# A change to a kernel

A Trainium2 kernel in raw Bass. Each change is traced through the code before it is run; then its result is given, and at the end why.

## The inputs

From the reference program:

~~~python
kernel_name = 'mk_macaron_d1_jaxref_r8_de7a00'
~~~

The reference program's inputs, by name, type and shape:

~~~text
L0_attn_x: float32 [8, 256, 128]
L0_attn_w_q: float32 [128, 128]
L0_attn_w_k: float32 [128, 128]
L0_attn_w_v: float32 [128, 128]
L0_attn_w_o: float32 [128, 128]
L0_ffn_Wg: float32 [128, 8]
L0_ffn_bg: float32 [8]
L0_ffn_W1: float32 [8, 128, 512]
L0_ffn_b1: float32 [8, 512]
L0_ffn_W2: float32 [8, 512, 128]
L0_ffn_b2: float32 [8, 128]
L0_ffn_gamma: float32 [128]
L0_ffn_beta: float32 [128]
~~~

## The kernel

This version passes the check below. Parts that the changes do not touch are left out, as marked.

~~~python
from contextlib import ExitStack
import concourse.bass as bass
import numpy as np
from concourse import mybir
F32 = mybir.dt.float32
F32R = mybir.dt.float32r
U32 = mybir.dt.uint32
ALU = mybir.AluOpType
ACT = mybir.ActivationFunctionType
AX = mybir.AxisListType
P = 128
BATCH, SEQ, D = 8, 256, 128
HEADS, HD = 16, 8
EXPERTS, HID = 8, 512
LN_EPS = 1e-5
TOKENS = BATCH * SEQ
TILES = TOKENS // P
GROUP = 512
GROUPS = TOKENS // GROUP
GT = GROUP // P
CH = HID // P
BT = SEQ // P
HG = 4
SLOT = P // HG
TU = 16
SU = 8
SCALE = HD ** -0.5
SMALL = 9
M0, M1 = 6, 7
class Steps:
    def __init__(self, base):
        self.base, self.n = base, 0
    def up(self):
        self.n += 1
        return 1
# ... lines 36 to 43 stand in the diff
            return ctx.enter_context(nc.sbuf_tensor(name, shape, dt))
        def sem(name):
            return ctx.enter_context(nc.semaphore(name))
        ps = ctx.enter_context(nc.psum_tensor("ps", [P, 8, 512], F32))
        gate_rows = nc.dram_tensor("gate_rows", [2 * GROUPS, EXPERTS, GROUP], F32, kind="Internal").ap()
        x_tok = sb("x_tok", [P, TILES, D])
# ... lines 50 to 53 left out
        ident = sb("ident", [P, P])
# ... lines 55 to 62 left out
        wa_hi = sb("wa_hi", [P, 6, P], F32R)
        wa_lo = sb("wa_lo", [P, 6, P], F32R)
        sel_r = sb("sel_r", [P, 4, HG, P], F32R)
# ... lines 66 to 100 left out
        prob = stage[:, :].rearrange("p (u n) -> p u n", u=TU)
        qk4 = ring_hi[:, :].rearrange("p (s g m n) -> p s g m n", s=2, g=HG, m=2)
        ax_hi = x_hi[:, 0:512].rearrange("p (s n) -> p s n", s=2)
        ax_lo = x_lo[:, 0:512].rearrange("p (s n) -> p s n", s=2)
        rot_hi = x_hi[:, 512:1536].rearrange("p (s m n) -> p s m n", s=2, m=2)
        rot_lo = x_lo[:, 512:1536].rearrange("p (s m n) -> p s m n", s=2, m=2)
        qs4 = ring_lo[:, 1024:2048].rearrange("p (g n) -> p g n", g=HG)
        shift = ring_lo[:, 2048:3072]
        shift_v = shift.rearrange("p (t h c) -> p t h c", t=BT, h=HEADS)
        yt_hi = ring_lo[:, 3072:3328]
        yt_lo = ring_lo[:, 3328:3584]
        t_cos = bcast[:, 0:512].rearrange("p (m n) -> p m n", m=2)
        t_sin = bcast[:, 512:1024].rearrange("p (m n) -> p m n", m=2)
        rot = bcast[:, 1024:1536].rearrange("p (m n) -> p m n", m=2)
        y4 = bcast[:, 1536:2560].rearrange("p (g n) -> p g n", g=HG)
        y_tok = bcast[:, 2560:2816].rearrange("p (t n) -> p t n", t=BT)
        v4 = ring_g[:, :].rearrange("p (s t h c) -> p s t h c", s=2, t=BT, h=HEADS)
# ... lines 118 to 130 left out
        gt_filled, gt_copied, gt_stored, base_filled = (
            sem("gt_filled"), sem("gt_copied"), sem("gt_stored"), sem("base_filled"))
# ... lines 133 to 139 left out
        qk_filled, cos_done, qks_filled, sin_done, rot_ready = (
            sem("qk_filled"), sem("cos_done"), sem("qks_filled"), sem("sin_done"), sem("rot_ready"))
        v_filled, v_ready, sel_filled, qk4_ready = sem("v_filled"), sem("v_ready"), sem("sel_filled"), sem("qk4_ready")
        s_filled, max_done, shift_ready = sem("s_filled"), sem("max_done"), sem("shift_ready")
        qs_filled, qs_ready = sem("qs_filled"), sem("qs_ready")
        t_filled, exp_done = sem("t_filled"), sem("exp_done")
        pv_filled, y4_ready, yq_filled, y_ready = sem("pv_filled"), sem("y4_ready"), sem("yq_filled"), sem("y_ready")
        yt_filled, ythi_done, yt_ready, o_filled, att_done = (
            sem("yt_filled"), sem("ythi_done"), sem("yt_ready"), sem("o_filled"), sem("att_done"))
        stored = sem("stored")
        block = ctx.enter_context(nc.Block())
        def tiles(g, n=GT):
            return bass.ds(g * n, n)
        @block.sync
        def _(sp):
# ... lines 155 to 162 left out
            def store_x(g):
                sp.wait_ge(x_done, GROUPS + g + 1)
                sp.dma_start(out[tiles(g), :, :].rearrange("t p d -> p t d"),
                             x_tok[:, tiles(g), :]).then_inc(stored, 16)
# ... lines 167 to 208 left out
        def _(gp):
# ... lines 210 to 226 left out
            def low_rotated(b, p):
                gp.wait_ge(rot_hi_done, b + 1)
                gp.tensor_tensor(rot_lo[:, p, :, :], rot, rot_hi[:, p, :, :].bitcast(F32),
                                 ALU.subtract).then_inc(rot_ready, 1)
# ... lines 231 to 296 left out
        def _(pe):
            def pass3(out_ap, wh, wl, vh, vl, start=True, stop=True):
                pe.matmul(out_ap, wh, vh, start=start, stop=False)
                pe.matmul(out_ap, wh, vl, start=False, stop=False)
                return pe.matmul(out_ap, wl, vh, start=False, stop=stop)
            def transpose_x(n, bank=M0):
                pe.wait_ge(ln_done, n + 1)
                for t in range(GT):
                    mm = pe.transpose(ps[:, bank, t * P:(t + 1) * P], xn[:, t, :], ident[:, :])
                mm.then_inc(xt_filled, 1)
            def router(n, bank=M1):
                pe.wait_ge(xt_copied, n + 1)
                for t in range(GT):
                    mm = pe.matmul(ps[:, bank, t * EXPERTS:(t + 1) * EXPERTS], x_t[:, t * P:(t + 1) * P],
                                   wg_sb[:, :], start=True, stop=True)
                mm.then_inc(logits_filled, 1)
            def transpose_gates(n, bank=M1):
                pe.wait_ge(gates_ready, n + 1)
                for t in range(GT):
                    mm = pe.transpose(ps[0:EXPERTS, bank, t * P:(t + 1) * P], gates[:, t, :], ident[:, :])
                mm.then_inc(gt_filled, 1)
            def base(n, g):
# ... lines 319 to 322 left out
                pe.matmul(ps[:, M0, :], ident_r[:, :], x_lo[:, cols], start=False, stop=True).then_inc(base_filled, 1)
# ... lines 324 to 336 left out
            def down(n, e):
# ... lines 338 to 340 left out
                for c in range(CH):
                    pe.wait_ge(lo_done, s * CH + c + 1)
                    w = slice(c * P, (c + 1) * P)
                    mm = pass3(ps[:, 4 + e % 2, :], w_hi[:, 1, e, w], w_lo[:, 1, e, w],
                               g_hi[:, e % 2, c, :], g_lo[:, e % 2, c, :], c == 0, c == CH - 1)
                mm.then_inc(down_filled, 1)
            def transpose_out(n, bank=M1):
                pe.wait_ge(acc_done, EXPERTS * (n + 1))
                for t in range(GT):
                    mm = pe.transpose(ps[:, bank, t * P:(t + 1) * P], acc[:, t * P:(t + 1) * P], ident[:, :])
                mm.then_inc(tail_filled, 1)
            def a_transpose_x(b):
                pe.wait_ge(a_ln_done, b + 1)
# ... lines 354 to 387 stand in the diff
                    down(n, e)
                    if e == 0 and not (isinstance(g, int) and g == 0):
                        transpose_out(n - 1)
                    if e == 4 and not last:
                        transpose_x(n + 1)
                    if e + 2 < EXPERTS:
                        up(n, g, e + 2, first)
# ... lines 395 to 407 left out
            def first_head():
                transpose_x(0)
                pe.wait_ge(small_loaded, 16 * SMALL)
                router(0)
# ... lines 412 to 415 left out
            def second_head():
                pe.wait_ge(gt_copied, GROUPS + 1)
# ... lines 418 to 489 stand in the diff
                    mm = pe.transpose(ps[:, M1 - t, g * P:(g + 1) * P], y4[:, g, t * P:(t + 1) * P], ident[:, :])
                mm.then_inc(yq_filled, 1)
# ... lines 492 to 618 stand in the diff
                    batch(2 * i + 2, 0)
# ... lines 620 to 627 stand in the diff
                project_out(BATCH - 1)
            pe.wait_ge(eye_loaded, 16)
            pe.wait_ge(eye_split, 1)
            first_head()
            body(0, 0, first=True)
            with pe.Fori(1, GROUPS - 1) as g:
# ... lines 634 to 642 left out
        def _(act):
            def copy_x(n, g, bank=M0):
                act.wait_ge(xt_filled, n + 1)
                act.activation(x_t[:, :], ps[:, bank, :], ACT.Copy)
                act.activation(x_hi[:, bass.ds(g * GROUP, GROUP)], ps[:, bank, :], ACT.Copy).then_inc(xt_copied, 1)
            def copy_gates(n, bank=M1):
                act.wait_ge(gt_filled, n + 1)
                if not (isinstance(n, int) and n == 0):
                    act.wait_ge(gt_stored, 16 * n)
                act.activation(gates_t[:, :], ps[0:EXPERTS, bank, :], ACT.Copy).then_inc(gt_copied, 1)
# ... lines 653 to 663 left out
            def a_copy_x(b, p):
                act.wait_ge(a_xt_filled, b + 1)
                act.activation(ax_hi[:, p, :], ps[:, M1, 0:SEQ], ACT.Copy).then_inc(a_xhi_done, 1)
            def body(phase, g, last=False):
                n = phase * GROUPS + g
                for e in range(EXPERTS):
# ... lines 670 to 673 left out
                    if not last:
                        if e == 3:
                            copy_x(n + 1, g + 1)
                        if e == 6:
# ... lines 678 to 750 stand in the diff
                    batch(2 * i + 2, 0)
                batch(5, 1)
                batch(6, 0, project_next=False)
                batch(7, 1, place_next=False, project_next=False)
                copy_weighed(BATCH - 1, 1)
                copy_y(BATCH - 1)
            act.wait_ge(consts_set, 3)
            act.activation(rden[:, 0:GT], neg_half, ACT.Gelu)
            act.wait_ge(small_loaded, 16 * SMALL)
            copy_x(0, 0)
            gelu(0, 0)
            copy_gates(0)
            gelu(0, 1)
# ... lines 764 to 770 stand in the diff
            gelu(GROUPS, 1)
            body(1, 0)
# ... lines 773 to 776 left out
        def _(vec):
# ... lines 778 to 796 left out
            def norm_in(g, n, stats_part=True, apply_part=True):
                if stats_part:
                    norm_stats(lambda t: x_tile(g, t, GT), GT, pre_norm, n)
                if apply_part:
                    norm_apply(lambda t: xn[:, t, :], lambda t: x_tile(g, t, GT), GT, pre_norm, n)\
                        .then_inc(ln_done, 1)
            def low_x(n, g, bank=M0):
                vec.wait_ge(xt_copied, n + 1)
                cols = bass.ds(g * GROUP, GROUP)
                vec.tensor_tensor(x_lo[:, cols], ps[:, bank, :], x_hi[:, cols].bitcast(F32),
                                  ALU.subtract).then_inc(xlo_done, 1)
            def gating(n, first_part=True, second_part=True, bank=M1):
                iota_b = iota_sb[:, :].unsqueeze(1).broadcast_to([P, GT, EXPERTS])
                if first_part:
                    at = Steps(n * GATE_STEPS)
                    vec.wait_ge(logits_filled, n + 1)
                    vec.tensor_tensor(logits[:, :, :], ps[:, bank, 0:GT * EXPERTS].rearrange("p (t e) -> p t e", t=GT),
                                      bg_sb[:, :].unsqueeze(1).broadcast_to([P, GT, EXPERTS]),
                                      ALU.add).then_inc(gate_steps, at.up())
                    vec.wait_ge(gate_steps, at.now())
# ... lines 817 to 819 left out
                    op.then_inc(gate_steps, at.up())
                    vec.wait_ge(gate_steps, at.now())
                    vec.tensor_tensor(gap, top[:, :, 1], top[:, :, 0], ALU.subtract).then_inc(gap_ready, 1)
                    for t in range(GT):
                        op = vec.max_index(top_at[:, t, :], top[:, t, :], logits[:, t, :])
                    op.then_inc(gate_steps, at.up())
                    vec.wait_ge(gate_steps, at.now())
                    vec.tensor_copy(top_f[:, :, :], top_at[:, :, 0:2]).then_inc(gate_steps, at.up())
                    vec.wait_ge(gate_steps, at.now())
# ... lines 829 to 832 left out
                if second_part:
                    at = Steps(n * GATE_STEPS + 4)
                    vec.wait_ge(e2_ready, n + 1)
                    vec.tensor_scalar(share2[:, :], e2, 1.0, None, ALU.add).then_inc(gate_steps, at.up())
                    vec.wait_ge(gate_steps, at.now())
                    vec.reciprocal(share1, share2[:, :]).then_inc(gate_steps, at.up())
                    vec.wait_ge(gate_steps, at.now())
                    vec.tensor_tensor(share2[:, :], e2, share1, ALU.mult).then_inc(gate_steps, at.up())
                    vec.tensor_tensor(pick1[:, :, :], pick1[:, :, :],
                                      share1.unsqueeze(2).broadcast_to([P, GT, EXPERTS]), ALU.mult)
                    vec.wait_ge(gate_steps, at.now())
                    vec.tensor_tensor(gates[:, :, :], gates[:, :, :],
                                      share2[:, :].unsqueeze(2).broadcast_to([P, GT, EXPERTS]),
                                      ALU.mult).then_inc(gate_steps, at.up())
                    vec.wait_ge(gate_steps, at.now())
                    vec.tensor_tensor(gates[:, :, :], gates[:, :, :], pick1[:, :, :], ALU.add).then_inc(gates_ready, 1)
                    assert 4 + at.n == GATE_STEPS
            def scale_out(n, e):
# ... lines 851 to 857 left out
                if e == 0:
# ... lines 859 to 862 left out
                    vec.tensor_tensor(acc[:, :], ps[:, M0, :], tmp[:, 0, :], ALU.add).then_inc(acc_done, 1)
            def low_g(n, e):
                s = n * EXPERTS + e
                for c in range(CH):
                    vec.wait_ge(gelu_done, s * CH + c + 1)
                    vec.tensor_tensor(g_lo[:, e % 2, c, :], g_full[:, c, :], g_hi[:, e % 2, c, :].bitcast(F32),
                                      ALU.subtract).then_inc(lo_done, 1)
# ... lines 870 to 886 left out
            def a_norm(b, stats_part=True, apply_part=True):
                if stats_part:
                    norm_stats(lambda t: x_tile(b, t, BT), BT, att_norm, b)
                if apply_part:
                    norm_apply(lambda t: xn[:, t, :], lambda t: x_tile(b, t, BT), BT, att_norm, b)\
                        .then_inc(a_ln_done, 1)
            def a_low_x(b, p):
# ... lines 894 to 906 stand in the diff
                    vec.wait_ge(rot_ready, b)
                vec.tensor_tensor(rot, t_cos, t_sin, ALU.add).then_inc(rot_sum, 1)
                vec.wait_ge(rot_sum, b + 1)
# ... lines 910 to 920 stand in the diff
                    vec.wait_ge(att_loaded, 32)
                    vec.tensor_copy(sel_r[:, :, :, :].rearrange("p a g m -> p (a g m)"), sel_raw)\
# ... lines 923 to 926 left out
                if e == 2:
                    a_norm(0, stats_part=False)
                    wa_flat = wa_hi[:, :, :].rearrange("p a m -> p (a m)")
                    vec.tensor_copy(wa_flat, wa_raw).then_inc(att_split, 1)
                    vec.wait_ge(att_split, 2)
                    vec.tensor_tensor(wa_lo[:, :, :].rearrange("p a m -> p (a m)"), wa_raw,
                                      wa_flat.bitcast(F32), ALU.subtract).then_inc(att_split, 1)
                if e == 3:
                    a_norm(1, apply_part=False)
                if e == 4:
# ... lines 937 to 948 stand in the diff
                    scale_out(n, e)
                    if e == 5 and not last:
                        gating(n + 1, second_part=False)
# ... lines 952 to 955 left out
                    if first and e + 4 < EXPERTS:
                        split_high(e + 4)
                    behind = not (isinstance(g, int) and g == 0)
# ... lines 959 to 962 left out
                    if not last:
                        if e == 1:
# ... lines 965 to 967 left out
                            norm_in(g + 1, n + 1, apply_part=False)
                        if e == 2:
                            norm_in(g + 1, n + 1, stats_part=False)
                        if e == 4:
                            low_x(n + 1, g + 1)
                        if e == 5:
                            gating(n + 1, first_part=False)
# ... lines 975 to 981 stand in the diff
                elif last:
                    finish(g, n)
            def first_head():
                norm_in(0, 0)
                split_high(0)
                low_x(0, 0)
# ... lines 988 to 990 left out
                gating(0)
                split_high(3)
# ... lines 993 to 999 stand in the diff
                vec.wait_ge(yq_filled, 2 * b + t + 1)
                heads = ps[:, M1 - t, :].rearrange("p (h c) -> p h c", h=HEADS)
                if t == 1 or not (isinstance(b, int) and b == 0):
                    vec.wait_ge(y_ready, 2 * b + t)
                vec.reciprocal(rden[:, :], heads[:, :, HD]).then_inc(rden_ready, 1)
                vec.wait_ge(rden_ready, 2 * b + t + 1)
                vec.tensor_tensor(y_tok[:, t, :].rearrange("p (h c) -> p h c", h=HEADS), heads[:, :, 0:HD],
                                  rden[:, :].unsqueeze(2).broadcast_to([P, HEADS, HD]),
# ... lines 1008 to 1060 stand in the diff
                maxima(0, 1)
                a_norm(2, apply_part=False)
                maxima(0, 2)
                a_norm(2, stats_part=False)
                maxima(0, 3)
                vec.wait_ge(shift_zeroed, 1)
                negate(0, 0)
                maxima(0, 4, 5, 6, 7)
                negate(0, 1)
                batch(0, 0, tail=False)
# ... lines 1071 to 1073 left out
                batch(5, 1, norm=False)
                batch(6, 0, project_next=False, norm=False)
                batch(7, 1, place_next=False, project_next=False, norm=False)
                divide(BATCH - 1, 0)
                divide(BATCH - 1, 1)
                low_y(BATCH - 1)
                add_attention(BATCH - 1)
            vec.wait_ge(eye_loaded, 16)
# ... lines 1082 to 1088 stand in the diff
                body(0, g)
            body(0, GROUPS - 1, last=True)
# ... lines 1091 to 1097 left out
def shape_constants():
    pair = np.arange(HD // 2, dtype=np.float32)
# ... lines 1100 to 1107 left out
    parts = ((0, 2), (1,), (0, 1), (2,))
# ... lines 1109 to 1118 left out
def kernel(L0_attn_x, L0_attn_w_q, L0_attn_w_k, L0_attn_w_v, L0_attn_w_o, L0_ffn_Wg, L0_ffn_bg, L0_ffn_W1,
# ... lines 1120 to 1122 left out
    def rows(a):
# ... lines 1124 to 1149 left out
~~~

## The check

Each version is built for the chip and then run in the instruction-level simulator with its race detector on. The run must end, and the outputs must be finite and agree with the reference within bounds. A version can fail by a data race, a semaphore race, a deadlock, NaN or inf, wrong values, a read of memory that it has not written, or a refusal by the build. The simulator fills memory that was never written with NaN and refuses most reads of bytes that still belong to an earlier tile.

## Change 1, to the kernel above

~~~diff
--- before.py
+++ after.py
@@ -36,8 +36,12 @@
     def now(self):
         return self.base + self.n
 GATE_STEPS = 8
-CLOCK_UNITS = (0, 2, 4, 9, 10, 12)
-START_SCORES, START_SCORES_T = 1, 1
+STEPS = 8
+MAX_BUF, EXP_BUF = 2, 1
+EXP_BANK = 2 * MAX_BUF
+HEAD_X, HEAD_R = 2, 3
+KEEP_STEPS = (1, 3, 5, 7)
+START_SCORES = 1
 def build(nc, x, w1, w2, wg, bg, b1, b2, gamma, beta, watt, rope, sel, ones_at, eye, iota8, out):
     with ExitStack() as ctx:
         def sb(name, shape, dt=F32):
@@ -354,34 +358,34 @@
                 for t in range(BT):
                     mm = pe.transpose(ps[:, M1, t * P:(t + 1) * P], xn[:, t, :], ident[:, :])
                 mm.then_inc(a_xt_filled, 1)
-            def project(p, first_w):
+            def project(p, first_w, bank):
                 for m in range(2):
-                    mm = pass3(ps[:, M0, m * SEQ:(m + 1) * SEQ], wa_hi[:, first_w + m, :], wa_lo[:, first_w + m, :],
+                    mm = pass3(ps[:, bank, m * SEQ:(m + 1) * SEQ], wa_hi[:, first_w + m, :], wa_lo[:, first_w + m, :],
                                ax_hi[:, p, :], ax_lo[:, p, :])
                 return mm
-            def qk(b, p):
+            def qk(b, p, bank=M1):
                 pe.wait_ge(a_xlo_done, b + 1)
-                project(p, 0).then_inc(qk_filled, 1)
-            def qk_swapped(b, p):
+                project(p, 0, bank).then_inc(qk_filled, 1)
+            def qk_swapped(b, p, bank=M1):
                 pe.wait_ge(cos_done, b + 1)
-                project(p, 2).then_inc(qks_filled, 1)
-            def values(b, p):
+                project(p, 2, bank).then_inc(qks_filled, 1)
+            def values(b, p, bank=M1):
                 for t in range(BT):
                     rows = slice(t * P, (t + 1) * P)
-                    mm = pass3(ps[:, M0, rows], ax_hi[:, p, rows], ax_lo[:, p, rows], wa_hi[:, 4, :], wa_lo[:, 4, :])
+                    mm = pass3(ps[:, bank, rows], ax_hi[:, p, rows], ax_lo[:, p, rows], wa_hi[:, 4, :], wa_lo[:, 4, :])
                 mm.then_inc(v_filled, 1)
             def start_attention(e):
                 if e == 3:
                     a_transpose_x(0)
                 if e == 5:
                     pe.wait_ge(att_split, 3)
-                    qk(0, 0)
+                    qk(0, 0, M0)
                     a_transpose_x(1)
                 if e == 6:
-                    qk_swapped(0, 0)
+                    qk_swapped(0, 0, M0)
                 if e == 7:
                     pe.wait_ge(sin_done, 1)
-                    qk(1, 1)
+                    qk(1, 1, M0)
             def body(phase, g, first=False, last=False):
                 n = phase * GROUPS + g
                 for e in range(EXPERTS):
@@ -418,72 +422,82 @@
                 up(GROUPS, 0, 0)
                 base(GROUPS, 0)
                 up(GROUPS, 0, 1)
-            def place(b, p, g):
+            def place(b, p, g, bank):
                 if g == 0:
                     pe.wait_ge(rot_ready, b + 1)
                 for m in range(2):
-                    o = ps[:, M1 - g % 2, m * SEQ:(m + 1) * SEQ]
+                    o = ps[:, bank, m * SEQ:(m + 1) * SEQ]
                     pe.matmul(o, sel_r[:, 2 * m, g, :], rot_hi[:, p, m, :], start=True, stop=False)
                     mm = pe.matmul(o, sel_r[:, 2 * m + 1, g, :], rot_lo[:, p, m, :], start=False, stop=True)
                 mm.then_inc(sel_filled, 1)
             def keep_clock(bank, times):
                 for _ in range(times):
                     pe.matmul(ps[:, bank, :], ident_r[:, :], sel_r[:, 0, :, :], start=True, stop=True)
-            def scores(b, p, *us):
+            def scores_part(p, u, gg):
+                pair, t, jp = u // 4, u // 2 % 2, (u + 1) % 2
+                for jj in range(2):
+                    r = slice(SLOT * (2 * jp + jj), SLOT * (2 * jp + jj + 1))
+                    mm = pe.matmul(ps[:, 2 * (u % MAX_BUF) + jj, gg * SEQ:(gg + 1) * SEQ],
+                                   qk4[r, p, 2 * pair + gg, 0, t * P:(t + 1) * P],
+                                   qk4[r, p, 2 * pair + gg, 1, :], start=True, stop=True)
+                return mm
+            def scores_t_part(p, v, gg):
+                pair, t, jp = v // 4, v // 2 % 2, v % 2
+                g = 2 * pair + gg
+                for jj in range(2):
+                    r = slice(SLOT * (2 * jp + jj), SLOT * (2 * jp + jj + 1))
+                    mm = pe.matmul(ps[:, EXP_BANK + 2 * (v % EXP_BUF) + jj, gg * SEQ:(gg + 1) * SEQ],
+                                   qk4[r, p, g, 1, t * P:(t + 1) * P], qs4[r, g, :], start=True, stop=True)
+                return mm
+            def scores_free(b, u):
+                pe.wait_ge(max_done, SU * b + u + 1)
+                if u % 4 == 0:
+                    pe.wait_ge(qk4_ready, 4 * b + 2 * (u // 4) + 2)
+            def first_scores(*us):
                 for u in us:
-                    pair, t, jp = u // 4, u // 2 % 2, u % 2
-                    pe.wait_ge(max_done, SU * b + u + 1)
-                    if u % 4 == 0:
-                        pe.wait_ge(qk4_ready, 4 * b + 2 * pair + 2)
-                    if isinstance(b, int) and b == 0:
-                        keep_clock(2 * (u % 2), START_SCORES)
-                    for gg in range(2):
-                        for jj in range(2):
-                            r = slice(SLOT * (2 * jp + jj), SLOT * (2 * jp + jj + 1))
-                            mm = pe.matmul(ps[:, 2 * (u % 2) + jj, gg * SEQ:(gg + 1) * SEQ],
-                                           qk4[r, p, 2 * pair + gg, 0, t * P:(t + 1) * P],
-                                           qk4[r, p, 2 * pair + gg, 1, :], start=True, stop=True)
-                    mm.then_inc(s_filled, 1)
-            def place_shifted(b, p, pair):
+                    scores_free(0, u)
+                    keep_clock(2 * (u % MAX_BUF), START_SCORES)
+                    scores_part(0, u, 0)
+                    scores_part(0, u, 1).then_inc(s_filled, 1)
+            def step(b, p, v, scores_next):
+                q = 1 - p
+                if scores_next:
+                    scores_free(b + 1, v)
+                if v % 4 == 0:
+                    pe.wait_ge(qs_ready, 2 * b + v // 4 + 1)
+                pe.wait_ge(exp_done, STEPS * b + v + 1)
+                if v in KEEP_STEPS:
+                    keep_clock(EXP_BANK + 2 * (v % EXP_BUF), 1)
+                scores_t_part(p, v, 0)
+                if scores_next:
+                    scores_part(q, v, 0)
+                scores_t_part(p, v, 1).then_inc(t_filled, 1)
+                if scores_next:
+                    scores_part(q, v, 1).then_inc(s_filled, 1)
+            def place_shifted(b, p, pair, bank=M0):
                 pe.wait_ge(shift_ready, 2 * b + pair + 1)
                 for gg in range(2):
                     g = 2 * pair + gg
                     at = gg * SEQ
-                    pe.matmul(ps[:, M1 - pair, at:at + SEQ], sel_r[:, 0, g, :], rot_hi[:, p, 0, :],
+                    pe.matmul(ps[:, bank, at:at + SEQ], sel_r[:, 0, g, :], rot_hi[:, p, 0, :],
                               start=True, stop=False, skip_group_check=True)
-                    pe.matmul(ps[:, M1 - pair, at:at + SEQ], sel_r[:, 1, g, :], rot_lo[:, p, 0, :],
+                    pe.matmul(ps[:, bank, at:at + SEQ], sel_r[:, 1, g, :], rot_lo[:, p, 0, :],
                               start=False, stop=False, skip_group_check=True)
                     for t in range(BT):
-                        mm = pe.matmul(ps[:, M1 - pair, at + t * P:at + (t + 1) * P],
+                        mm = pe.matmul(ps[:, bank, at + t * P:at + (t + 1) * P],
                                        shift[:, t * 512 + g * P:t * 512 + (g + 1) * P], ident_r[:, :],
                                        start=False, stop=(t == BT - 1), skip_group_check=True)
                 mm.then_inc(qs_filled, 1)
-            def scores_t(b, p, *us):
-                for u in us:
-                    pair, t, j = u // 8, u // 4 % 2, u % 4
-                    pe.wait_ge(exp_done, TU * b + u + 1)
-                    if u % 8 == 0:
-                        pe.wait_ge(qs_ready, 2 * b + pair + 1)
-                    first = isinstance(b, int) and b == 0
-                    keep_clock(4 + u % 2, START_SCORES_T if first else int(u in CLOCK_UNITS))
-                    r = slice(SLOT * j, SLOT * (j + 1))
-                    for gg in range(2):
-                        g = 2 * pair + gg
-                        mm = pe.matmul(ps[:, 4 + u % 2, gg * SEQ:(gg + 1) * SEQ],
-                                       qk4[r, p, g, 1, t * P:(t + 1) * P], qs4[r, g, :], start=True, stop=True)
-                    mm.then_inc(t_filled, 1)
-            def weigh(b, p, pair, *parts):
-                if 0 in parts:
-                    pe.wait_ge(exp_done, TU * b + 8 * pair + 8 + 2)
-                for part in parts:
-                    gg, t = part // 2, part % 2
-                    for j in range(4):
-                        h = 4 * (2 * pair + gg) + j
-                        mm = pe.matmul(ps[SLOT * j:SLOT * (j + 1), M0 + pair, gg * SEQ:(gg + 1) * SEQ],
-                                       v4[:, p, t, h, :], prob[:, 8 * pair + 4 * t + j, gg * SEQ:(gg + 1) * SEQ],
-                                       start=(t == 0), stop=(t == BT - 1))
-                if 3 in parts:
-                    mm.then_inc(pv_filled, 1)
+            def weigh(b, p, pair):
+                pe.wait_ge(exp_done, STEPS * b + 4 * pair + 4 + EXP_BUF)
+                for gg in range(2):
+                    for t in range(BT):
+                        for j in range(4):
+                            h = 4 * (2 * pair + gg) + j
+                            mm = pe.matmul(ps[SLOT * j:SLOT * (j + 1), M0 + pair, gg * SEQ:(gg + 1) * SEQ],
+                                           v4[:, p, t, h, :], prob[:, 8 * pair + 4 * t + j, gg * SEQ:(gg + 1) * SEQ],
+                                           start=(t == 0), stop=(t == BT - 1))
+                mm.then_inc(pv_filled, 1)
             def turn_y(b, t):
                 pe.wait_ge(y4_ready, 2 * b + 2)
                 for g in range(HG):
@@ -492,127 +506,100 @@
             def transpose_y(b):
                 pe.wait_ge(y_ready, 2 * b + 2)
                 for t in range(BT):
-                    mm = pe.transpose(ps[:, M1, t * P:(t + 1) * P], y_tok[:, t, :], ident[:, :])
+                    mm = pe.transpose(ps[:, M0, t * P:(t + 1) * P], y_tok[:, t, :], ident[:, :])
                 mm.then_inc(yt_filled, 1)
             def project_out(b):
                 pe.wait_ge(yt_ready, b + 1)
                 for t in range(BT):
                     rows = slice(t * P, (t + 1) * P)
-                    mm = pass3(ps[:, M1, rows], yt_hi[:, rows], yt_lo[:, rows], wa_hi[:, 5, :], wa_lo[:, 5, :])
+                    mm = pass3(ps[:, M0, rows], yt_hi[:, rows], yt_lo[:, rows], wa_hi[:, 5, :], wa_lo[:, 5, :])
                 mm.then_inc(o_filled, 1)
             def batch(b, p, tail=True, place_next=True, project_next=True):
                 q, last = 1 - p, not place_next
-                if place_next:
-                    if tail:
-                        pe.wait_ge(att_done, b)
-                    pe.wait_ge(qs_ready, 2 * b + 1)
-                    place(b + 1, q, 0)
+                step(b, p, 0, place_next)
+                if last:
+                    pe.wait_ge(v_ready, BATCH)
                 if tail:
-                    pe.wait_ge(y4_ready, 2 * b - 1)
-                else:
-                    pe.wait_ge(v_ready, 1)
-                if place_next:
-                    place(b + 1, q, 1)
-                scores_t(b, p, 0, 1)
-                if place_next:
-                    scores(b + 1, q, 0)
-                    place(b + 1, q, 2)
-                place_shifted(b, p, 1)
-                scores_t(b, p, 2)
-                if place_next:
-                    scores(b + 1, q, 1)
-                    pe.wait_ge(qs_ready, 2 * b + 2)
-                    place(b + 1, q, 3)
-                scores_t(b, p, 3)
+                    weigh(b - 1, q, 1)
+                if place_next:
+                    place(b + 1, q, 2, M0)
+                step(b, p, 1, place_next)
+                if tail:
+                    turn_y(b - 1, 0)
                 if place_next:
                     pe.wait_ge(qk4_ready, 4 * b + 7)
                 else:
-                    pe.wait_ge(att_done, b)
+                    pe.wait_ge(y4_ready, 2 * b)
+                    transpose_x(GROUPS, HEAD_X)
+                place_shifted(b, p, 1)
+                step(b, p, 2, place_next)
+                if tail:
+                    pe.wait_ge(qs_ready, 2 * b + 2)
+                    turn_y(b - 1, 1)
+                if place_next:
+                    if tail:
+                        pe.wait_ge(y_ready, 2 * b - 1)
+                    place(b + 1, q, 3, M1)
+                step(b, p, 3, place_next)
+                if last:
+                    router(GROUPS, HEAD_R)
                 if project_next:
+                    pe.wait_ge(qk4_ready, 4 * b + 8)
                     a_transpose_x(b + 2)
-                scores_t(b, p, 4)
-                if place_next:
-                    scores(b + 1, q, 2)
-                    pe.wait_ge(qk4_ready, 4 * b + 8)
-                scores_t(b, p, 5)
+                if tail:
+                    transpose_y(b - 1)
+                step(b, p, 4, place_next)
+                if tail:
+                    project_out(b - 1)
                 if project_next:
                     qk(b + 2, p)
-                if tail:
-                    weigh(b - 1, q, 1, 0)
-                scores_t(b, p, 6)
-                if tail:
-                    weigh(b - 1, q, 1, 1)
-                if place_next:
-                    scores(b + 1, q, 3)
-                scores_t(b, p, 7)
+                step(b, p, 5, place_next)
                 if project_next:
                     qk_swapped(b + 2, p)
                 if tail:
-                    weigh(b - 1, q, 1, 2)
-                if place_next:
-                    scores(b + 1, q, 4)
-                if tail:
-                    weigh(b - 1, q, 1, 3)
-                scores_t(b, p, 8)
-                if tail:
-                    turn_y(b - 1, 0)
-                if last:
-                    transpose_x(GROUPS, 2)
-                scores_t(b, p, 9)
+                    pe.wait_ge(att_done, b + 1)
+                if place_next:
+                    place_shifted(b + 1, q, 0)
+                step(b, p, 6, place_next)
+                if place_next:
+                    pe.wait_ge(qs_ready, 2 * b + 3)
+                weigh(b, p, 0)
                 if project_next:
                     pe.wait_ge(sin_done, b + 3)
                 if place_next:
                     values(b + 1, q)
-                    scores(b + 1, q, 5)
-                scores_t(b, p, 10)
-                if place_next:
+                step(b, p, 7, place_next)
+                if project_next:
                     pe.wait_ge(v_ready, b + 2)
-                if tail:
-                    turn_y(b - 1, 1)
-                if place_next:
-                    scores(b + 1, q, 6)
-                    if tail:
-                        pe.wait_ge(y_ready, 2 * b - 1)
-                    place_shifted(b + 1, q, 0)
-                scores_t(b, p, 11)
-                if place_next:
-                    pe.wait_ge(qs_ready, 2 * b + 3)
-                if tail:
-                    transpose_y(b - 1)
+                    place(b + 2, p, 0, M1)
+                    pe.wait_ge(y4_ready, 2 * b + 1)
+                    place(b + 2, p, 1, M0)
                 if last:
-                    router(GROUPS, 3)
-                weigh(b, p, 0, 0)
-                if place_next:
-                    scores(b + 1, q, 7)
-                scores_t(b, p, 12)
-                weigh(b, p, 0, 1)
-                if tail:
-                    project_out(b - 1)
-                scores_t(b, p, 13)
-                weigh(b, p, 0, 2, 3)
-                scores_t(b, p, 14, 15)
-                if last:
-                    transpose_gates(GROUPS, 3)
+                    transpose_gates(GROUPS, HEAD_R)
             def attention():
-                place(0, 0, 0)
-                qk_swapped(1, 1)
+                place(0, 0, 0, M1)
+                qk_swapped(1, 1, M0)
                 pe.wait_ge(sin_done, 2)
-                place(0, 0, 1)
+                place(0, 0, 1, M0)
                 transpose_out(GROUPS - 1, 3)
                 pe.wait_ge(qk4_ready, 1)
-                place(0, 0, 2)
-                scores(0, 0, 0)
+                place(0, 0, 2, M1)
+                first_scores(0)
                 pe.wait_ge(qk4_ready, 2)
-                place(0, 0, 3)
+                place(0, 0, 3, M0)
                 pe.wait_ge(post_ready, GROUPS)
-                scores(0, 0, 1)
+                first_scores(1)
                 pe.wait_ge(ones_set, 1)
                 pe.wait_ge(qk4_ready, 4)
-                values(0, 0)
-                scores(0, 0, 2, 3, 4)
+                values(0, 0, M0)
+                first_scores(2, 3, 4)
                 pe.wait_ge(shift_zeroed, 1)
-                place_shifted(0, 0, 0)
-                scores(0, 0, 5, 6, 7)
+                place_shifted(0, 0, 0, M1)
+                first_scores(5, 6, 7)
+                pe.wait_ge(qs_ready, 1)
+                place(1, 1, 0, M1)
+                pe.wait_ge(v_ready, 1)
+                place(1, 1, 1, M0)
                 batch(0, 0, tail=False)
                 with pe.Fori(0, 2) as i:
                     batch(2 * i + 1, 1)
@@ -620,8 +607,8 @@
                 batch(5, 1)
                 batch(6, 0, project_next=False)
                 batch(7, 1, place_next=False, project_next=False)
-                pe.wait_ge(att_done, BATCH)
-                weigh(BATCH - 1, 1, 1, 0, 1, 2, 3)
+                pe.wait_ge(y4_ready, 2 * BATCH - 1)
+                weigh(BATCH - 1, 1, 1)
                 turn_y(BATCH - 1, 0)
                 turn_y(BATCH - 1, 1)
                 transpose_y(BATCH - 1)
@@ -678,73 +665,74 @@
                             copy_gates(n + 1)
                     elif phase == 0 and e in (3, 5):
                         a_copy_x(e // 2 - 1, e // 2 - 1)
-            def copy_values(b, p):
+            def copy_values(b, p, bank=M1):
                 act.wait_ge(v_filled, b + 1)
                 act.activation(v4[:, p, :, :, 0:HD],
-                               ps[:, M0, 0:SEQ].rearrange("p (t h c) -> p t h c", t=BT, h=HEADS),
+                               ps[:, bank, 0:SEQ].rearrange("p (t h c) -> p t h c", t=BT, h=HEADS),
                                ACT.Copy).then_inc(v_ready, 1)
-            def copy_placed(b, p, g):
+            def copy_placed(b, p, g, bank):
                 act.wait_ge(sel_filled, 4 * b + g + 1)
-                act.activation(qk4[:, p, g, :, :], ps[:, M1 - g % 2, :].rearrange("p (m n) -> p m n", m=2),
+                act.activation(qk4[:, p, g, :, :], ps[:, bank, :].rearrange("p (m n) -> p m n", m=2),
                                ACT.Identity, bias=shift_row[:, :]).then_inc(qk4_ready, 1)
-            def copy_shifted(b, pair):
+            def copy_shifted(b, pair, bank=M0):
                 act.wait_ge(qs_filled, 2 * b + pair + 1)
                 act.activation(qs4[:, 2 * pair:2 * pair + 2, :],
-                               ps[:, M1 - pair, :].rearrange("p (g n) -> p g n", g=2), ACT.Copy).then_inc(qs_ready, 1)
-            def exps(b, *us):
-                for u in us:
-                    act.wait_ge(t_filled, TU * b + u + 1)
-                    act.activation(prob[:, u, :], ps[:, 4 + u % 2, :], ACT.Exp, scale=SCALE).then_inc(exp_done, 1)
+                               ps[:, bank, :].rearrange("p (g n) -> p g n", g=2), ACT.Copy).then_inc(qs_ready, 1)
+            def exps(b, v):
+                at = EXP_BANK + 2 * (v % EXP_BUF)
+                act.wait_ge(t_filled, STEPS * b + v + 1)
+                act.activation(prob[:, 2 * v:2 * v + 2, :], ps[:, at:at + 2, :], ACT.Exp, scale=SCALE)\
+                    .then_inc(exp_done, 1)
             def copy_weighed(b, pair):
                 act.wait_ge(pv_filled, 2 * b + pair + 1)
                 act.activation(y4[:, 2 * pair:2 * pair + 2, :],
                                ps[:, M0 + pair, :].rearrange("p (g n) -> p g n", g=2), ACT.Copy).then_inc(y4_ready, 1)
             def copy_y(b):
                 act.wait_ge(yt_filled, b + 1)
-                act.activation(yt_hi, ps[:, M1, 0:SEQ], ACT.Copy).then_inc(ythi_done, 1)
+                act.activation(yt_hi, ps[:, M0, 0:SEQ], ACT.Copy).then_inc(ythi_done, 1)
             def batch(b, p, tail=True, place_next=True, project_next=True):
                 q, last = 1 - p, not place_next
-                if place_next:
-                    copy_placed(b + 1, q, 0)
-                    copy_placed(b + 1, q, 1)
-                exps(b, 0, 1)
-                if place_next:
-                    copy_placed(b + 1, q, 2)
+                exps(b, 0)
+                if tail:
+                    copy_weighed(b - 1, 1)
+                if place_next:
+                    copy_placed(b + 1, q, 2, M0)
+                exps(b, 1)
+                if last:
+                    copy_x(GROUPS, 0, HEAD_X)
                 copy_shifted(b, 1)
                 exps(b, 2)
                 if place_next:
-                    copy_placed(b + 1, q, 3)
+                    copy_placed(b + 1, q, 3, M1)
                 exps(b, 3)
                 if project_next:
                     a_copy_x(b + 2, p)
-                exps(b, 4, 5, 6, 7)
-                if tail:
-                    copy_weighed(b - 1, 1)
-                exps(b, 8)
-                if last:
-                    copy_x(GROUPS, 0, 2)
-                exps(b, 9)
-                if place_next:
-                    copy_values(b + 1, q)
-                exps(b, 10)
-                if place_next:
-                    copy_shifted(b + 1, 0)
-                exps(b, 11)
                 if tail:
                     copy_y(b - 1)
-                exps(b, 12, 13)
+                exps(b, 4)
+                exps(b, 5)
+                if place_next:
+                    copy_shifted(b + 1, 0)
+                exps(b, 6)
                 copy_weighed(b, 0)
-                exps(b, 14, 15)
+                if place_next:
+                    copy_values(b + 1, q)
+                exps(b, 7)
+                if project_next:
+                    copy_placed(b + 2, p, 0, M1)
+                    copy_placed(b + 2, p, 1, M0)
                 if last:
-                    copy_gates(GROUPS, 3)
+                    copy_gates(GROUPS, HEAD_R)
             def attention():
-                copy_placed(0, 0, 0)
-                copy_placed(0, 0, 1)
-                copy_placed(0, 0, 2)
-                copy_placed(0, 0, 3)
+                copy_placed(0, 0, 0, M1)
+                copy_placed(0, 0, 1, M0)
+                copy_placed(0, 0, 2, M1)
+                copy_placed(0, 0, 3, M0)
                 act.wait_ge(ones_set, 1)
-                copy_values(0, 0)
-                copy_shifted(0, 0)
+                copy_values(0, 0, M0)
+                copy_shifted(0, 0, M1)
+                copy_placed(1, 1, 0, M1)
+                copy_placed(1, 1, 1, M0)
                 batch(0, 0, tail=False)
                 with act.Fori(0, 2) as i:
                     batch(2 * i + 1, 1)
@@ -764,7 +752,7 @@
             with act.Fori(0, GROUPS - 1) as g:
                 body(0, g)
             body(0, GROUPS - 1, last=True)
-            act.sem_inc(exp_done, 2)
+            act.sem_inc(exp_done, EXP_BUF)
             act.wait_ge(att_split, 3)
             attention()
             gelu(GROUPS, 0)
@@ -894,13 +882,13 @@
                 vec.wait_ge(a_xhi_done, b + 1)
                 vec.tensor_tensor(ax_lo[:, p, :], ps[:, M1, 0:SEQ], ax_hi[:, p, :].bitcast(F32),
                                   ALU.subtract).then_inc(a_xlo_done, 1)
-            def rotate_cos(b):
+            def rotate_cos(b, bank=M1):
                 vec.wait_ge(qk_filled, b + 1)
-                vec.tensor_tensor(t_cos, ps[:, M0, :].rearrange("p (m n) -> p m n", m=2),
+                vec.tensor_tensor(t_cos, ps[:, bank, :].rearrange("p (m n) -> p m n", m=2),
                                   rope_sb[:, 0:1, :].broadcast_to([P, 2, SEQ]), ALU.mult).then_inc(cos_done, 1)
-            def rotate_sin(b, p):
+            def rotate_sin(b, p, bank=M1):
                 vec.wait_ge(qks_filled, b + 1)
-                vec.tensor_tensor(t_sin, ps[:, M0, :].rearrange("p (m n) -> p m n", m=2),
+                vec.tensor_tensor(t_sin, ps[:, bank, :].rearrange("p (m n) -> p m n", m=2),
                                   rope_sb[:, 1:2, :].broadcast_to([P, 2, SEQ]), ALU.mult).then_inc(sin_done, 1)
                 vec.wait_ge(sin_done, b + 1)
                 if not (isinstance(b, int) and b == 0):
@@ -910,11 +898,12 @@
                 vec.tensor_copy(rot_hi[:, p, :, :], rot).then_inc(rot_hi_done, 1)
             def maxima(b, *us):
                 for u in us:
-                    pair, t, jp = u // 4, u // 2 % 2, u % 2
+                    pair, t, jp = u // 4, u // 2 % 2, (u + 1) % 2
+                    at = 2 * (u % MAX_BUF)
                     vec.wait_ge(s_filled, SU * b + u + 1)
                     vec.tensor_reduce(
                         mx[:, t, :].rearrange("p (r g j) -> p r j g", r=2, g=2)[:, pair, 2 * jp:2 * jp + 2, :],
-                        ps[:, 2 * (u % 2):2 * (u % 2) + 2, :].rearrange("p j (g n) -> p j g n", g=2),
+                        ps[:, at:at + 2, :].rearrange("p j (g n) -> p j g n", g=2),
                         AX.X, ALU.max).then_inc(max_done, 1)
             def start_attention(e):
                 if e == 0:
@@ -937,12 +926,12 @@
                     a_low_x(0, 0)
                     a_norm(1, stats_part=False)
                 if e == 5:
-                    rotate_cos(0)
+                    rotate_cos(0, M0)
                 if e == 6:
-                    rotate_sin(0, 0)
+                    rotate_sin(0, 0, M0)
                     a_low_x(1, 1)
                 if e == 7:
-                    rotate_cos(1)
+                    rotate_cos(1, M0)
             def body(phase, g, first=False, last=False):
                 n = phase * GROUPS + g
                 for e in range(EXPERTS):
@@ -975,7 +964,7 @@
                     elif phase == 0:
                         start_attention(e)
                 if last and phase == 0:
-                    rotate_sin(1, 1)
+                    rotate_sin(1, 1, M0)
                     finish(g, n, apply_part=False, bank=3)
                     maxima(0, 0)
                     finish(g, n, stats_part=False, bank=3)
@@ -993,7 +982,7 @@
                 low_g(0, 0)
                 low_g(0, 1)
             def negate(b, pair):
-                vec.wait_ge(max_done, SU * b + 4 * pair + 4 + 2)
+                vec.wait_ge(max_done, SU * b + 4 * pair + 4 + MAX_BUF)
                 vec.tensor_scalar(shift_v[:, :, 8 * pair:8 * pair + 8, 24:25].rearrange("p t h c -> p t (h c)"),
                                   mx[:, :, 8 * pair:8 * pair + 8], -1.0, None, ALU.mult).then_inc(shift_ready, 1)
             def divide(b, t):
@@ -1008,53 +997,55 @@
                                   ALU.mult).then_inc(y_ready, 1)
             def low_y(b):
                 vec.wait_ge(ythi_done, b + 1)
-                vec.tensor_tensor(yt_lo, ps[:, M1, 0:SEQ], yt_hi.bitcast(F32), ALU.subtract).then_inc(yt_ready, 1)
+                vec.tensor_tensor(yt_lo, ps[:, M0, 0:SEQ], yt_hi.bitcast(F32), ALU.subtract).then_inc(yt_ready, 1)
             def add_attention(b):
                 vec.wait_ge(o_filled, b + 1)
-                vec.tensor_tensor(x_tok[:, tiles(b, BT), :], ps[:, M1, 0:SEQ].rearrange("p (t d) -> p t d", t=BT),
+                vec.tensor_tensor(x_tok[:, tiles(b, BT), :], ps[:, M0, 0:SEQ].rearrange("p (t d) -> p t d", t=BT),
                                   x_tok[:, tiles(b, BT), :], ALU.add).then_inc(att_done, 1)
             def batch(b, p, tail=True, place_next=True, project_next=True, norm=True):
                 last = not place_next
                 if place_next:
-                    maxima(b + 1, 0, 1)
-                if project_next:
-                    a_low_x(b + 2, p)
+                    maxima(b + 1, 0)
+                if last:
+                    norm_in(0, GROUPS)
+                if place_next:
+                    maxima(b + 1, 1)
+                if tail:
+                    divide(b - 1, 0)
                 if place_next:
                     maxima(b + 1, 2)
-                if project_next:
-                    rotate_cos(b + 2)
+                if last:
+                    low_x(GROUPS, 0, HEAD_X)
+                if tail:
+                    divide(b - 1, 1)
                 if place_next:
                     maxima(b + 1, 3)
                     negate(b + 1, 0)
                 if project_next:
+                    a_low_x(b + 2, p)
+                if tail:
+                    low_y(b - 1)
+                if place_next:
+                    maxima(b + 1, 4)
+                if tail:
+                    add_attention(b - 1)
+                if project_next:
+                    rotate_cos(b + 2)
+                if last:
+                    gating(GROUPS, second_part=False, bank=HEAD_R)
+                if place_next:
+                    maxima(b + 1, 5)
+                if project_next:
                     rotate_sin(b + 2, p)
                 if place_next:
-                    maxima(b + 1, 4)
+                    maxima(b + 1, 6)
                 if norm:
                     a_norm(b + 3, apply_part=False)
-                if last:
-                    norm_in(0, GROUPS)
-                if tail:
-                    divide(b - 1, 0)
-                if place_next:
-                    maxima(b + 1, 5)
-                if last:
-                    low_x(GROUPS, 0, 2)
-                if tail:
-                    divide(b - 1, 1)
-                if last:
-                    gating(GROUPS, second_part=False, bank=3)
-                if place_next:
-                    maxima(b + 1, 6)
+                if place_next:
+                    maxima(b + 1, 7)
+                    negate(b + 1, 1)
                 if norm:
                     a_norm(b + 3, stats_part=False)
-                if tail:
-                    low_y(b - 1)
-                if place_next:
-                    maxima(b + 1, 7)
-                    negate(b + 1, 1)
-                if tail:
-                    add_attention(b - 1)
                 if last:
                     gating(GROUPS, first_part=False)
             def attention():
@@ -1082,7 +1073,7 @@
             vec.tensor_copy(ident_r[:, :], ident[:, :]).then_inc(eye_split, 1)
             vec.wait_ge(x_loaded[0], 16)
             first_head()
-            vec.sem_inc(max_done, 2)
+            vec.sem_inc(max_done, MAX_BUF)
             vec.sem_inc(att_done, 1)
             body(0, 0, first=True)
             with vec.Fori(1, GROUPS - 1) as g:
~~~

### Trace

1. Hunks in order.
- Constants: `STEPS = 8`, `MAX_BUF, EXP_BUF = 2, 1`, `EXP_BANK = 4`, `HEAD_X, HEAD_R = 2, 3`, `KEEP_STEPS`; the old clock constants go.
- PE `project/qk/qk_swapped/values`: the bank becomes a parameter (default M1=7; M0=6 in the startup).
- PE `place`, `first_scores`, `step`, `place_shifted`, `weigh`: score-transposes now go in pairs into banks 4 and 5, and `exp_done` counts 8 per batch.
- PE `batch/attention`: reordered; y transposes and output projection move to bank 6.
- ACT `exps`: one activation over two banks and two `prob` slots; copies take banks; order changed; `sem_inc(exp_done, 1)`.
- DVE: rotate banks, `maxima` parity, `low_y/add_attention` bank 6, batch order.

2. Units. `scores_part`: jp=(u+1)%2, banks 2(u%2)+jj, rows SLOT*(2jp+jj). `maxima` uses the same jp, banks `at:at+2`, and writes columns 2jp..2jp+2. They agree. `scores_t_part`: v → pair v//4, t v//2%2, jp v%2, j=2jp+jj; `exps` writes prob[2v+jj]=8pair+4t+2jp+jj. `weigh` reads 8pair+4t+j, which agrees. In a step the score rows use jp=(v+1)%2 and the transpose rows v%2, so row tiles differ and so do banks (0-3 against 4-5). Row tiles within one unit go to banks differing by jj. No two row tiles share a bank at one time, provided consecutive units are separated: bank 4 is reused only after exp.

3. Counters. `exp_done` begins at 1. Step(b,v) waits 8b+v+1, meaning exps through 8b+v-1 are complete: the bank pair is free. `weigh(b,pair)` waits 8b+4pair+5, so exps through 8b+4pair+3 are done: all of that pair. `max_done` begins at 2; unit u waits 8b+u+1, so the maximum two units earlier is done. Negate waits 8b+4pair+6: correct.

Is `prob` overwritten early? exps(b,0..3) write slots 0-7, read by weigh(b-1,0), which PE issued before step(b-1,7); t_filled of a later matmul completes after it. exps(b,4..) write slots 8-15, read by weigh(b-1,1), issued before step(b,1). Closed, since matmuls complete in program order by the Trainium skill's TensorE page.

4. Banks 6 and 7 at startup. Before: qk(1,1,M0), read by rotate_cos(1). place(0,0,0,M1) waits rot_ready ≥1; bank 7 was last read by a_low_x(1,1), DVE. Body e==6 issues rotate_sin(0,0), then a_low_x(1,1), and rotate_cos(1) after; rot_ready(0) comes from gp and does not cover a_low_x(1,1). However the old code had place(…,0) on M1 and the same wait; qk(1,1,M0) waits only sin_done, but its `project` waits a_xlo_done 2 through `qk`, which is a_low_x(1). Closed.
qk_swapped(1,1) waits cos_done 2. place 1 on M0 waits sin_done 2. place 2 on M1 waits qk4_ready 1; place 3 on M0 waits 2. values on M0 waits 4. place_shifted(0,0,0,M1): qk4_ready 4 covers bank 7. place(1,1,0,M1): qs_ready 1 frees bank 7; rot_ready 2. place(1,1,1,M0): v_ready 1. All ACT orders match: placed 0..3, values, shifted, placed 1,0 and 1,1.

5. Can `place(1,1,0)` overwrite qk4 or rot early? qk4 has two slots; copy_placed(1,1,·) writes slot 1, first use. rot_hi slot 1 was filled by rotate_sin(1).

6. Batch(0,0), tail False. PE: step 0: scores_free(1,0): max_done 9, meaning maxima(0,6) done; qk4_ready 4*1+2=6, ok. qs_ready 1. exp_done 1. place(1,1,2,M0): bank 6 read by copy_placed(1,1,1), qk4_ready 6, waited in step 0. Step 1: exp_done 2. Wait qk4_ready 7, then place_shifted(0,0,1) on M0: shift_ready 2. Step 2. place(1,1,3,M1): bank 7 last read by copy_placed(1,0), ok. Step 3. qk4_ready 8; a_transpose_x(2) on M1. step 4: scores_free(1,4): qk4_ready 4+2+2=8 ok. ACT order: exps 0, placed 2, exps 1, copy_shifted(0,1), exps 2, placed 3, exps 3, a_copy_x(2), exps 4. Matches.
qk(2,0,M1): waits a_xlo_done 3, bank 7 free. step 5. qk_swapped waits cos_done 3. place_shifted(1,1,0) on M0: shift_ready 3, from negate(1,0), after maxima(1,3) with max_done 8+4+2=14. Bank 6: last reader copy_shifted(0,1), qs_ready 2, waited by step 4 (v%4==0, 2*0+1+1=2). ok. Step 6; qs_ready 3 frees bank 6 for weigh(0,0). Then sin_done 3, values(1,1) on M1. step 7: v_ready 2, place(2,0,0,M1) with rot_ready 3; y4_ready 1; place(2,0,1,M0). ACT: exps 5, shifted(1,0), exps 6, weighed(0,0), values(1), exps 7, placed. Matches.

7. qs4 reuse: copy_shifted(b+1,0) writes qs4 groups 0-1 after exps(b,5); readers are steps 0-3 of b, already done. copy_shifted(b,1) writes groups 2-3 after exps(b,1); prior readers, steps 4-7 of b-1, done before. shift half: negate(b+1,1) writes column set pair 1; place_shifted(b,1) read it. negate waits maxima(b+1,7), s_filled from step 7 after place_shifted(b,1). negate(b+1,0) writes pair 0 read by place_shifted(b,0), issued in batch b-1.

8. Is rot_hi/rot_lo slot p reused safely? rotate_sin(b+2,p) writes rot_hi[p], read by place_shifted(b,1), issued before step 1. DVE's wait qks_filled b+3 follows it on PE. Closed. `rot_lo` comes after rot_hi_done. qk4[p] rewritten by copy_placed(b+2,p,0) after exps(b,7): its readers for group 0 ended by step 3 of b, and scores of b by batch b-1. sel_filled follows on PE. Group 1 likewise. copy_placed(b+2,p,2) is in the next batch, and readers end at step 7 of b. ax_hi[p]: a_copy_x(b+2,p) in batch b writes ax_hi[p]; its last reader values(b,p) was issued in batch b-1. ok. v4[q]: copy_values(b+1,q) overwrites v(b-1), read by weigh(b-1,1) earlier in batch b. ok.

9. Batch(1,1), tail. step 0 (b=1): scores_free(2,0): qk4_ready 10, so both placed of batch 2 done and bank 6 free, since copy_placed(2,0,1) counts 10. weigh(0,0→q,1) writes M0+1 = bank 7: last read by copy_placed(2,0,0), qk4 9. ok. place(2,0,2,M0). step 1: exps(1,1). turn_y(0,0): y4_ready 2, writes ps[M1-0]=7 after copy_weighed has read bank 7; fine. Then qk4_ready 11, place_shifted(1,1,1,M0). step 2. qs_ready 4 = 2b+2; turn_y(0,1) writes bank 6: free. y_ready wait 2b-1=1: divide(0,0) done with bank 7; place(2,0,3,M1). step 3. qk4_ready 12, a_transpose_x(3) M1. transpose_y(0): y_ready 2, bank 6 free after divide(0,1). step 4; project_out(0): yt_ready 1, which is low_y after copy_y: bank 6 free. qk(3) M1. Wait att_done b+1=2 (initial 1 plus one): add_attention(0) done. place_shifted(2,0,0) M0. Good.

10. Deadlock order. DVE batch 1: maxima 0,1, divide(0,0), maxima 2, divide(0,1), maxima 3, negate, a_low_x(3), low_y(0), maxima 4, add_attention, rotate_cos, maxima 5, rotate_sin, maxima 6, a_norm(4), maxima 7. PE: s_filled 0 (step 0), 1, turn_y 0, step 2, turn_y 1, step 3, a_transpose, transpose_y, step 4, project_out, qk, step 5, qk_swapped; all in the same order. Does step 2's scores wait hold? max_done 8·2+3: maxima(2,0). Fine. ACT: exps 0, copy_weighed(0,1), placed 2, exps 1, shifted, exps 2, placed 3, exps 3, a_copy_x, copy_y, exps 4. Matches PE. a_norm(b+3) is consumed by a_transpose_x(b+3) in the next batch: xn written at the end of batch b, read by a_transpose_x(b+2) earlier; stats and apply both follow low_x. Initial: a_norm(2) is before batch 0. norm(b=4) gives a_norm(7); batch 5 has norm False. For a_norm(b+3), x_tile is not yet changed. Fine.

11. Batch(6,0): project_next False, place_next True. qk4_ready 4*6+7=31; place(7,1,3,M1); no wait for 32 until scores_free(7,4): 4·7+4=32 at step 4. turn_y etc ok. att_done 7. values(7,1) on M1: bank 7 last read copy_placed(7,3), 32 ok; no sin_done wait needed. step 7; v_ready is not waited here. place(b+2) absent. Batch 7: step 0 no scores; v_ready 8 frees bank 7, weigh(6,1) M1. step 1. turn_y(6,0) M1: y4_ready 14. `pe.wait_ge(y4_ready, 14)` ; transpose_x(GROUPS, 2): bank 2 last read by maxima(7,7); ln_done from norm_in. norm_in is DVE, run after maxima(7,7) in order, and ln_done then implies bank 2/3 reads completed. Its x tiles 0..3 had attention added from batches 0 and 1. xn: a_transpose_x(7) done. place_shifted(7,1,1) M0: bank 6 last read copy_weighed(6,0), y4_ready 13 ≤14. step 2: scores none. qs_ready 16 then turn_y(6,1) bank 6. step 3; router in bank 3: waits xt_copied. Bank 3 free. transpose_y(6) etc. att_done 8. weigh(7,0) M0: add_attention(6) done. ok. step 7; transpose_gates bank 3 waits gates_ready, issued last by DVE. ACT copy_gates last. ok. Its `router` and low_x: ACT copy_x(GROUPS,0,2) after exps 1 and before copy_shifted; x_hi overwritten, columns 0:512.

12. That x_hi range aliases: `ax_hi = x_hi[:, 0:512]`. copy_x(GROUPS,0) writes columns 0:512 = ax_hi; readers are values(7,1), issued in batch 6. ok: xt_filled follows on PE. x_lo 0:512 = ax_lo likewise. rot_hi at 512:1536 remains in use by place_shifted(7,1); untouched. x_t is not aliased on printed lines.

13. DVE batch 7: norm_in, divide(6,0), low_x, divide(6,1), low_y, add, gating first. PE: turn_y(6,0) comes before transpose_x; divide fine. low_x waits xt_copied: ACT copy_x after exps 1. turn_y(6,1) next. gating waits logits: router after step 3; low_y and add_attention do not depend on it. add_attention needs project_out after step 4; fine. gating second_part waits e2 by an ACT or gp exp, in left-out code; the old order was similar in kind. If ACT issues it, no printed line places it inside batch, so it is on another queue (`gap_ready`); unseen.

14. Tail: y4_ready 15, weigh(7,1) waits exp_done 65 = 64+1. Bank 7: turn_y(6,0) data read by divide(6,0), y_ready 13; transpose_y(6) waited y_ready 14. ok. turn_y(7,1) bank 6: y4_ready 16. fine. After: gelu/up into banks 0-3: second_head waits gt_copied. up(GROUPS,0,0) may use banks 0/1, last read by maxima. base writes M0, bank 6: add_attention(7) must be done; hidden lines of second_head hold that (bank changed from M1 to M0).

15. That last point: formerly add_attention read bank 7, and copy_weighed(7,0) then divide(7,1) read bank 6. Formerly divide(7,1) was covered by y_ready 16. Now add_attention(7) reads bank 6. `base` waits on left-out lines; project_out's PE order does not cover the DVE read. `second_head` runs `up(GROUPS, 0, 0)` before `base`; lines 418's preceding text is hidden, with room for one or two waits. base(0) adds x residual content? `low_x` wait alone would not cover add_attention(7), which is DVE after low_x. However second_head's position against attention is also hidden, and DVE work such as lo_done follows in `down`, later than base. This is a residual risk only.

16. ACT exp across two PSUM banks: [P,2,512] in, [P,2,512] out, legal; maxima already read two banks. ident_r keep_clock writes bank 4 alone after the exp wait: ok. sem_inc(exp_done,1) occurs before attention; banks 4/5 were last read by scale_out of phase 0: step(0,0) is gated by s_filled-chains, qs_ready 1 after DVE negate(0,0), after all scale_out. Closed.

17. No printed fault. The riskiest access is the shared use of bank 6 in batch, closed by `pe.wait_ge(att_done, b + 1)`; the open point is `base` after add_attention(7). The forecast is a pass.

Verdict before the run: it passes the check (chance of passing: 70 in 100).

### Result

The version failed with a data race.

~~~text
PsumBankConflict: PSUM bank conflict (core 0): DVE READ(ps) and the earlier PE WRITE(ps) both use PSUM bank 6, partitions 0-31, and nothing orders them: the earlier instruction is PE instruction #2223 and engine DVE is only synchronized with PE instructions through #2208.
Prior Instruction I-3170 :  PE Matmult out=[dt.float32@ps_set+3072:[[4096, 128], [1, 512]]] in=[dt.float32r@x_lo_set:[[2048, 128], [1, 512]], dt.float32r@ident_r_set:[[128, 128], [1, 128]]] start_tensor_calc=False stop_tensor_calc=True tile_size=(128, 128) tile_position=(0, 0)  update:S[base_filled]++1
Current Instruction I-6712 : DVE TensorTensor wait:S[o_filled]>=8 out=[dt.float32@x_tok_set+1792:[[2048, 128], [1, 256]]] in=[dt.float32@ps_set+3072:[[4096, 128], [1, 256]], dt.float32@x_tok_set+1792:[[2048, 128], [1, 256]]] op=AluOpType.add  update:S[att_done]++1
~~~

## Trying a fix

Step 15 found it: PE #2223, `base` updating `base_filled`, writes bank 6, while `add_attention(7)`, the DVE read waiting `o_filled` >= 8, knows PE only through #2208. `att_done` starts at 1, so the read ends at 9; `second_head` must wait `BATCH + 1` before `base`.

~~~diff
--- before.py
+++ after.py
@@ -421,4 +421,5 @@
                 pe.wait_ge(gt_copied, GROUPS + 1)
                 up(GROUPS, 0, 0)
+                pe.wait_ge(att_done, BATCH + 1)
                 base(GROUPS, 0)
                 up(GROUPS, 0, 1)
~~~

The count reaches 1 + 8 = 9 only when the last `add_attention` has read bank 6, so `base` then follows that read. `project_out(BATCH - 1)` carries the lower PE number, and the addition needs nothing from `base` or `up`, so no cycle appears. Bank 7 is closed by `y_ready`, banks 4 and 5 by the later `gelu` work. What remains is a second fault in left-out lines of the second phase; a pass is likely. Chance of passing: 87 in 100.

The patched version passed the check.

The run confirms that ordering `base(GROUPS, 0)` after the last `add_attention` clears the conflict and that no further fault shows in the check; the patched version was not run on a chip. The patch cures the fault. It gives up only the overlap of that addition with `base` and the PE work queued behind it, while `up(GROUPS, 0, 0)` stays free. A wait at the end of PE's `attention()` would also do, but would hold that `up` too.

## Why change 1 failed

The rule, from the message and the Trainium skill's PSUM page, is that two engines on one bank and quadrant need ordering. The `o_filled` wait orders the read after the projection; it does not order `base` after the read.

Before the change that read was in bank 7, and bank 6's last attention reader was `divide(7, 1)`, released by `transpose_y`'s wait for `y_ready` 16. The page measures PSUM_COLLISION and wrong read data, so a chip is exposed.

The trace in hindsight. Step 15 reached the exact pair, "Now add_attention(7) reads bank 6", and then filed it as "a residual risk only"; step 17 said "No printed fault". It assumed that an unseen wait might cover the read. The printed `second_head` shows `pe.wait_ge(gt_copied, GROUPS + 1)`, then `up(GROUPS, 0, 0)` and `base(GROUPS, 0)`. No line between them is left out, so step 14's "hidden lines of second_head hold that" and step 15's "preceding text is hidden" are false; only lines inside `up` and `base` are unseen.

`copy_gates(GROUPS, HEAD_R)` meets that wait inside ACT's batch 7, before the last `copy_y`, and its source, `gating(GROUPS, first_part=False)`, precedes `add_attention(BATCH - 1)` on DVE. `low_x(GROUPS, 0, HEAD_X)` precedes it there too, so a wait on either is met by work ahead of that read. The patched version waits for the count that the read itself raises.

Step 10 ends batch 1's order with a_norm(4), then maxima 7; the code puts the apply part after `negate(b + 1, 1)`. Step 4 says rot_ready does not cover `a_low_x(1, 1)`, and then closes through `qk`'s `a_xlo_done` wait, which holds. Step 8 has `place_shifted(b, 1)` "issued before step 1"; the code issues it between steps 1 and 2, and the conclusion still holds because `qks_filled` follows it on PE.

To carry over. When a change moves the last reader of a PSUM bank to another bank, find the next writer of that new bank, in a later phase too, and check that some wait at or ahead of it on its engine is met only after that reader completes, not already after earlier work of the reader's engine.
